# A change to a kernel

A Trainium2 kernel in raw Bass. Each change is traced through the code before it is run; then its result is given, and at the end why.

## The inputs

From the reference program:

~~~python
kernel_name = 'mk_dlrm_tower_d1_rec_r8_80fd6e'
~~~

The reference program's inputs, by name, type and shape:

~~~text
dense_ctx: float32 [2048, 16]
ids: int32 [2048, 27]
tbl_0: float32 [12500, 128]
tbl_1: float32 [1250, 128]
tbl_2: float32 [12500, 128]
tbl_3: float32 [12500, 128]
tbl_4: float32 [1250, 128]
tbl_5: float32 [1000, 128]
tbl_6: float32 [1000, 128]
tbl_7: float32 [125000, 128]
tbl_8: float32 [1000, 128]
tbl_9: float32 [1000, 128]
tbl_10: float32 [1000, 128]
tbl_11: float32 [1000, 128]
tbl_12: float32 [1000, 128]
tbl_13: float32 [1250, 128]
tbl_14: float32 [1000, 128]
tbl_15: float32 [1000, 128]
tbl_16: float32 [12500, 128]
tbl_17: float32 [1000, 128]
tbl_18: float32 [1250, 128]
tbl_19: float32 [1000, 128]
tbl_20: float32 [1250, 128]
tbl_21: float32 [1000, 128]
tbl_22: float32 [12500, 128]
tbl_23: float32 [12500, 128]
tbl_24: float32 [1000, 128]
tbl_25: float32 [12500, 128]
tbl_26: float32 [1000, 128]
W_top1: float32 [3823, 512]
b_top1: float32 [512]
W_top2: float32 [512, 256]
b_top2: float32 [256]
W_top3: float32 [256, 1]
~~~

## The kernel

This version passes the check below.

~~~python
from contextlib import ExitStack
import concourse.bass as bass
from concourse import mybir
F32 = mybir.dt.float32
F32R = mybir.dt.float32r
I32 = mybir.dt.int32
ACT = mybir.ActivationFunctionType
ALU = mybir.AluOpType
P = 128
def pair_layout(features, ctx_rows):
    deltas = (features - 1) // 2
    per_chunk = features // 3
    first_pair = features * P
    first_ctx = first_pair + features * (features - 1) // 2
    room = P - per_chunk * deltas
    ctx_in_chunk = [min(room, ctx_rows), ctx_rows - min(room, ctx_rows), 0]
    rows, taken = [], 0
    for c in range(3):
        rows.append([first_ctx + taken + k for k in range(ctx_in_chunk[c])])
        taken += ctx_in_chunk[c]
        for i in range(c * per_chunk, (c + 1) * per_chunk):
            for delta in range(1, deltas + 1):
                a, b = sorted((i, (i + delta) % features))
                rows[c].append(first_pair + a * features - a * (a + 1) // 2 + b - a - 1)
    return rows, ctx_in_chunk
def dlrm_tower(nc, ids, tables, ctx_t, w_dense, w_pairs, b1_t, w2, b2, w3, eye, out):
    B, NF = ids.shape
    D = tables[0].shape[1]
    HID1 = w_dense.shape[1]
    HID2 = w2.shape[1]
    TILES = B // P
    CTX = ctx_t.shape[0]
    assert D == P and B % P == 0 and TILES % 2 == 0 and NF % 3 == 0 and NF % 2 == 1
    assert HID1 == 512 and HID2 <= 512 and HID1 % P == 0
    pair_rows, ctx_in_chunk = pair_layout(NF, CTX)
    DELTAS = (NF - 1) // 2
    ROWS_I = NF // 3
    K_PAIR = [len(r) for r in pair_rows]
    CHUNKS = NF + 3
    C1 = HID1 // P
    QUADS = [list(range(f, min(f + 4, NF))) for f in range(0, NF, 4)]
    NQ = len(QUADS)
    QUARTERS = 4
    SLOTS = P // QUARTERS
    GROUPS = P // QUARTERS
    NB = 2
    BATCH_G = GROUPS // NB
    WRAP = DELTAS
    WIDE = NF + WRAP
    STAGES = 4
    ids_t = ids.rearrange("(t p) f -> t p f", p=P)
    out_t = out.rearrange("(t p) o -> t p o", p=P)
    pairs_d = nc.dram_tensor("pairs_dram", [QUARTERS, SLOTS, WIDE, GROUPS], F32, kind="Internal")
    pairs_rows = pairs_d.ap().rearrange("s r c g -> (s r) c g")
    with ExitStack() as ctx:
        def sb(name, shape, dt=F32):
            return ctx.enter_context(nc.sbuf_tensor(name, shape, dt))
        def pb(name, shape):
            return ctx.enter_context(nc.psum_tensor(name, shape, F32))
        def sem(name):
            return ctx.enter_context(nc.semaphore(name))
        w1_high = sb("w1_high", [P, CHUNKS, HID1], F32R)
        w1_low = sb("w1_low", [P, CHUNKS, HID1], F32R)
        w2_high = sb("w2_high", [P, C1, HID2], F32R)
        w2_low = sb("w2_low", [P, C1, HID2], F32R)
        b1_sb = sb("b1_sb", [P, C1])
        b2_rows = sb("b2_rows", [P, HID2])
        w3_rows = sb("w3_rows", [P, HID2])
        identity = sb("identity", [P, P])
        w_stage = sb("w_stage", [P, STAGES, HID1])
        idx = sb("idx", [P, 2, NF], I32)
        gathered = sb("gathered", [P, NF, D])
        emb = sb("emb", [P, P, NF])
        emb_high = sb("emb_high", [P, NF, P], F32R)
        emb_low = sb("emb_low", [P, NF, P], F32R)
        emb_high_f32 = emb_high[:].bitcast(F32)
        prod = sb("prod", [P, NF, GROUPS])
        inter = sb("inter", [P, 3, P])
        inter_high = sb("inter_high", [P, 3, P], F32R)
        inter_low = sb("inter_low", [P, 3, P], F32R)
        inter_high_f32 = inter_high[:].bitcast(F32)
        hid1 = sb("hid1", [P, HID1])
        hid1_t = hid1[:].rearrange("p (c b) -> p c b", c=C1)
        hid1_high = sb("hid1_high", [P, C1, P], F32R)
        hid1_low = sb("hid1_low", [P, C1, P], F32R)
        hid1_high_f32 = hid1_high[:].bitcast(F32)
        hid2 = sb("hid2", [P, HID2])
        y = sb("y", [P, 2, 1])
        p_hid1 = [pb(f"p_hid1_{k}", [P, HID1]) for k in range(2)]
        p_quad = [pb(f"p_quad_{k}", [P, 4, P]) for k in range(2)]
        p_prod = [pb(f"p_prod_{k}", [P, 512]) for k in range(2)]
        p_hid1_t = pb("p_hid1_t", [P, C1, P])
        p_hid2 = pb("p_hid2", [P, 512])
        consts_loaded = sem("consts_loaded")
        w_loaded = [sem(f"w_loaded_{k}") for k in range(STAGES)]
        ids_loaded = [sem(f"ids_loaded_{k}") for k in range(2)]
        quad_gathered = [sem(f"quad_gathered_{q}") for q in range(NQ)]
        prod_stored = sem("prod_stored")
        pairs_loaded = sem("pairs_loaded")
        last_pairs_loaded = sem("last_pairs_loaded")
        y_stored = sem("y_stored")
        quads_free = sem("quads_free")
        steps_reached = sem("steps_reached")
        quad_transposed = sem("quad_transposed")
        quad_used = sem("quad_used")
        prod_bank_done = sem("prod_bank_done")
        hid1_done = sem("hid1_done")
        hid1_transposed = sem("hid1_transposed")
        hid2_done = sem("hid2_done")
        w_high_done = sem("w_high_done")
        quad_copied = sem("quad_copied")
        prod_copied_act = sem("prod_copied_act")
        inter_high_done = sem("inter_high_done")
        hid1_relu_done = sem("hid1_relu_done")
        hid1_high_done = sem("hid1_high_done")
        zeroed = sem("zeroed")
        w_low_done = sem("w_low_done")
        quad_low_done = sem("quad_low_done")
        prod_copied_dve = sem("prod_copied_dve")
        inter_low_done = sem("inter_low_done")
        hid1_copied = sem("hid1_copied")
        hid1_low_done = sem("hid1_low_done")
        hid2_step = sem("hid2_step")
        y_ready = sem("y_ready")
        def wait(eng, s, value, carrier=None):
            if not isinstance(value, int) or value > 0:
                eng.wait_ge(s, value)
                if carrier is not None and not isinstance(value, int):
                    eng.sem_inc(carrier, 1)
        W1_CHUNKS = [("w1", c, P if c < NF else K_PAIR[c - NF]) for c in range(CHUNKS)]
        W2_PAIRS = [("w2", c, P) for c in range(0, C1, 2)]
        STAGED = W1_CHUNKS + W2_PAIRS
        pair_base = [sum(K_PAIR[:c]) for c in range(3)]
        PAIR_DMAS = 3 * QUARTERS + sum(1 for n in ctx_in_chunk if n)
        STORES = 2
        ALL_PARTS = [(c, s) for c in range(3) for s in range(QUARTERS)]
        LATE = 5
        CONSTS = 4
        def product_copy(b):
            src = p_prod[b][:, 0:BATCH_G * NF].rearrange("p (g c) -> p g c", c=NF)
            return prod[:, :, b * BATCH_G:(b + 1) * BATCH_G].rearrange("p c g -> p g c"), src
        def load_pairs(eng, parts, loaded):
            for c, s in parts:
                lo, i0 = ctx_in_chunk[c], c * ROWS_I
                src = bass.AP(pairs_d, ((s * SLOTS + i0) * WIDE + i0 + 1) * GROUPS,
                              [[(WIDE + 1) * GROUPS, ROWS_I], [GROUPS, DELTAS], [1, GROUPS]])
                eng.dma_start(inter[lo:lo + ROWS_I * DELTAS, c, s * GROUPS:(s + 1) * GROUPS],
                              src).then_inc(loaded, 16)
        block = ctx.enter_context(nc.Block())
        @block.sync
        def _(sp):
            def load_ids(t, par):
                sp.dma_start(idx[:, par, :], ids_t[t]).then_inc(ids_loaded[par], 16)
            def load_weight(n):
                kind, c, rows = STAGED[n]
                wait(sp, w_low_done, n - STAGES + 1, steps_reached)
                slot = n % STAGES
                if kind == "w1" and c < NF:
                    src, dst = w_dense[c * P:(c + 1) * P, :], w_stage[:, slot, :]
                elif kind == "w1":
                    src = w_pairs[pair_base[c - NF]:pair_base[c - NF] + rows, :]
                    dst = w_stage[0:rows, slot, :]
                else:
                    src = w2.rearrange("(c p) n -> p c n", p=P)[:, c:c + 2, :]
                    dst = w_stage[:, slot, :].rearrange("p (c n) -> p c n", c=2)
                sp.dma_start(dst, src).then_inc(w_loaded[slot], 16)
            def pairs_round_trip(t, parts):
                wait(sp, prod_copied_act, t + 1, steps_reached)
                wait(sp, prod_copied_dve, t + 1, steps_reached)
                wait(sp, pairs_loaded, t * (PAIR_DMAS * 16), steps_reached)
                sp.dma_start(pairs_rows[:, 0:NF, :], prod[:]).then_inc(prod_stored, 16)
                sp.dma_start(pairs_rows[:, NF:WIDE, :], prod[:, 0:WRAP, :]).then_inc(prod_stored, 16)
                wait(sp, inter_low_done, t, steps_reached)
                k = 0
                for c in range(3):
                    n = ctx_in_chunk[c]
                    if n:
                        sp.dma_start(inter[0:n, c, :],
                                     ctx_t[k:k + n, bass.ds(t * P, P)]).then_inc(pairs_loaded, 16)
                        k += n
                wait(sp, prod_stored, (t + 1) * (STORES * 16), steps_reached)
                load_pairs(sp, parts, pairs_loaded)
            def store_y(t, par):
                wait(sp, y_ready, t + 1, steps_reached)
                sp.dma_start(out_t[t], y[:, par, :]).then_inc(y_stored, 16)
            load_ids(0, 0)
            sp.dma_start(identity[:], eye).then_inc(consts_loaded, 16)
            for n in range(STAGES):
                load_weight(n)
            load_ids(1, 1)
            sp.dma_start(b1_sb[:], b1_t).then_inc(consts_loaded, 16)
            sp.dma_start(b2_rows[:], b2.partition_broadcast(P)).then_inc(consts_loaded, 16)
            sp.dma_start(w3_rows[:], w3.partition_broadcast(P)).then_inc(consts_loaded, 16)
            for n in range(STAGES, len(STAGED)):
                load_weight(n)
            def tile(t, par, more=True, parts=ALL_PARTS):
                if more:
                    wait(sp, quad_transposed, (t + 1) * NQ, steps_reached)
                    load_ids(t + 2, par)
                pairs_round_trip(t, parts)
            sp.wait_ge(zeroed, 1)
            tile(0, 0)
            with sp.Fori(0, TILES // 2 - 2) as i:
                for k in range(2):
                    tile(2 * i + 1 + k, (1 + k) % 2)
                    store_y(2 * i + k, k % 2)
            for t in range(TILES - 3, TILES - 1):
                tile(t, t % 2, more=t + 2 < TILES)
                store_y(t - 1, (t - 1) % 2)
            tile(TILES - 1, (TILES - 1) % 2, more=False, parts=ALL_PARTS[LATE:])
            store_y(TILES - 2, (TILES - 2) % 2)
            store_y(TILES - 1, (TILES - 1) % 2)
            sp.wait_ge(y_stored, TILES * 16)
        @block.gpsimd
        def _(pool):
            def gathers(t, par, loads):
                wait(pool, ids_loaded[par], loads * 16, quads_free)
                for q, quad in enumerate(QUADS):
                    wait(pool, quad_transposed, (t - 1) * NQ + q + 1, quads_free)
                    for f in quad:
                        pool.indirect_dma_start(
                            gathered[:, f, :], None, tables[f],
                            bass.IndirectOffsetOnAxis(ap=idx[:, par, f:f + 1], axis=0),
                        ).then_inc(quad_gathered[q], 16)
            gathers(0, 0, 1)
            gathers(1, 1, 1)
            with pool.Fori(1, TILES // 2) as i:
                for k in range(2):
                    gathers(2 * i + k, k, i + 1)
            pool.wait_ge(inter_low_done, TILES - 1)
            pool.wait_ge(prod_stored, TILES * (STORES * 16))
            load_pairs(pool, ALL_PARTS[:LATE], last_pairs_loaded)
        @block.scalar
        def _(act):
            def weight_high(n):
                kind, c, rows = STAGED[n]
                slot = n % STAGES
                act.wait_ge(w_loaded[slot], (n // STAGES + 1) * 16)
                if kind == "w1":
                    dst, src = w1_high[0:rows, c, :], w_stage[0:rows, slot, :]
                else:
                    dst = w2_high[:, c:c + 2, :].rearrange("p c n -> p (c n)")
                    src = w_stage[:, slot, :]
                nc.scalar.activation(dst, src, ACT.Copy).then_inc(w_high_done, 1)
            def quad_copies(t, q, par):
                f0, n = QUADS[q][0], len(QUADS[q])
                bank = p_quad[(par * NQ + q) % 2][:, 0:n, :]
                act.wait_ge(quad_transposed, t * NQ + q + 1)
                wait(act, quad_used, (t - 1) * NQ + q + 1)
                nc.scalar.activation(emb_high[:, f0:f0 + n, :], bank, ACT.Copy)
                if q == 0:
                    wait(act, prod_bank_done, t * NB)
                nc.scalar.activation(emb[:, :, f0:f0 + n].rearrange("p b f -> p f b"), bank,
                                     ACT.Copy).then_inc(quad_copied, 1)
            def copy_products(t):
                act.wait_ge(prod_bank_done, t * NB + 1)
                wait(act, prod_stored, t * (STORES * 16))
                nc.scalar.activation(*product_copy(0), ACT.Copy).then_inc(prod_copied_act, 1)
            def inter_to_high(t, by_gpsimd=0):
                act.wait_ge(pairs_loaded, (t + 1) * (PAIR_DMAS * 16) - by_gpsimd * 16)
                wait(act, last_pairs_loaded, by_gpsimd * 16)
                wait(act, hid1_done, t)
                nc.scalar.activation(inter_high[:], inter[:], ACT.Copy).then_inc(inter_high_done, 1)
            def relu1(t):
                act.wait_ge(hid1_transposed, t + 1)
                for c in range(C1):
                    nc.scalar.activation(hid1_t[:, c, :], p_hid1_t[:, c, :], ACT.Relu,
                                         bias=b1_sb[:, c:c + 1]).then_inc(hid1_relu_done, 1)
                act.wait_ge(hid1_relu_done, (t + 1) * C1)
                wait(act, hid2_done, t)
                nc.scalar.activation(hid1_high[:], hid1_t, ACT.Copy).then_inc(hid1_high_done, 1)
            def tile(t, par, first=False, final=False):
                for q in range(NQ):
                    if first:
                        for n in range(4 * q, min(4 * q + 4, NF)):
                            weight_high(n)
                    quad_copies(t, q, par)
                    if q == 4 and not first:
                        inter_to_high(t - 1)
                if first:
                    for n in range(NF, len(STAGED)):
                        weight_high(n)
                if not first and not final:
                    relu1(t - 1)
                copy_products(t)
                if final:
                    relu1(t - 1)
            act.wait_ge(consts_loaded, CONSTS * 16)
            act.wait_ge(zeroed, 1)
            tile(0, 0, first=True)
            tile(1, 1)
            tile(2, 0)
            with act.Fori(0, TILES // 2 - 2) as i:
                for k in range(2):
                    tile(2 * i + 3 + k, (1 + k) % 2)
            tile(TILES - 1, (TILES - 1) % 2, final=True)
            inter_to_high(TILES - 1, by_gpsimd=LATE)
            relu1(TILES - 1)
        @block.vector
        def _(dve):
            def weight_low(n):
                kind, c, rows = STAGED[n]
                slot = n % STAGES
                dve.wait_ge(w_high_done, n + 1)
                if kind == "w1":
                    dst, src = w1_low[0:rows, c, :], w_stage[0:rows, slot, :]
                    high = w1_high[:].bitcast(F32)[0:rows, c, :]
                else:
                    dst = w2_low[:, c:c + 2, :].rearrange("p c n -> p (c n)")
                    src = w_stage[:, slot, :]
                    high = w2_high[:].bitcast(F32)[:, c:c + 2, :].rearrange("p c n -> p (c n)")
                nc.vector.tensor_tensor(dst, src, high, ALU.subtract).then_inc(w_low_done, 1)
            def quad_low(t, q, par):
                f0, n = QUADS[q][0], len(QUADS[q])
                dve.wait_ge(quad_copied, t * NQ + q + 1)
                wait(dve, quad_used, (t - 1) * NQ + q + 1)
                nc.vector.tensor_tensor(emb_low[:, f0:f0 + n, :], p_quad[(par * NQ + q) % 2][:, 0:n, :],
                                        emb_high_f32[:, f0:f0 + n, :], ALU.subtract).then_inc(quad_low_done, 1)
            def copy_products(t):
                dve.wait_ge(prod_bank_done, t * NB + 2)
                wait(dve, prod_stored, t * (STORES * 16))
                nc.vector.tensor_copy(*product_copy(1)).then_inc(prod_copied_dve, 1)
            def inter_to_low(t):
                dve.wait_ge(inter_high_done, t + 1)
                nc.vector.tensor_tensor(inter_low[:], inter[:], inter_high_f32, ALU.subtract).then_inc(inter_low_done, 1)
            def copy_hid1(t, par):
                dve.wait_ge(hid1_done, t + 1)
                wait(dve, hid1_low_done, t)
                nc.vector.tensor_copy(hid1[:], p_hid1[par][:]).then_inc(hid1_copied, 1)
            def hid1_to_low(t):
                dve.wait_ge(hid1_high_done, t + 1)
                nc.vector.tensor_tensor(hid1_low[:], hid1_t, hid1_high_f32, ALU.subtract).then_inc(hid1_low_done, 1)
            def layer3(t, par):
                dve.wait_ge(hid2_done, t + 1)
                nc.vector.tensor_tensor(hid2[:], p_hid2[:, 0:HID2], b2_rows[:], ALU.add).then_inc(hid2_step, 1)
                dve.wait_ge(hid2_step, 2 * t + 1)
                nc.vector.tensor_scalar(hid2[:], hid2[:], 0.0, None, ALU.max).then_inc(hid2_step, 1)
                dve.wait_ge(hid2_step, 2 * t + 2)
                wait(dve, y_stored, (t - 1) * 16)
                nc.vector.tensor_tensor_reduce(out=hid2[:], in0=hid2[:], in1=w3_rows[:], scale=1.0, scalar=0.0,
                                               op0=ALU.mult, op1=ALU.add, accum_out=y[:, par, :]).then_inc(y_ready, 1)
            def tile(t, par, first=False, second=False, final=False):
                for q in range(NQ):
                    if first:
                        for n in range(4 * q, min(4 * q + 4, NF)):
                            weight_low(n)
                    quad_low(t, q, par)
                    if first:
                        continue
                    if q == 1 and not second:
                        layer3(t - 2, par)
                    if q == 4:
                        inter_to_low(t - 1)
                    if q == 5 and not final:
                        copy_hid1(t - 1, (par + 1) % 2)
                if first:
                    for n in range(NF, len(STAGED)):
                        weight_low(n)
                if not first and not final:
                    hid1_to_low(t - 1)
                copy_products(t)
                if final:
                    copy_hid1(t - 1, (par + 1) % 2)
                    hid1_to_low(t - 1)
            for bank in p_prod:
                nc.vector.memset(bank[:], 0.0)
            nc.vector.memset(inter[:], 0.0).then_inc(zeroed, 1)
            dve.wait_ge(zeroed, 1)
            dve.wait_ge(consts_loaded, CONSTS * 16)
            tile(0, 0, first=True)
            tile(1, 1, second=True)
            for t in range(2, 5):
                tile(t, t % 2)
            with dve.Fori(0, TILES // 2 - 3) as i:
                for k in range(2):
                    tile(2 * i + 5 + k, (1 + k) % 2)
            tile(TILES - 1, (TILES - 1) % 2, final=True)
            last = TILES - 1
            inter_to_low(last)
            layer3(last - 1, (last - 1) % 2)
            copy_hid1(last, last % 2)
            hid1_to_low(last)
            layer3(last, last % 2)
        @block.tensor
        def _(pe):
            def transpose_quad(t, q, par):
                n = len(QUADS[q])
                pe.wait_ge(quad_gathered[q], (t + 1) * (n * 16))
                wait(pe, quad_low_done, t * NQ + q - 1)
                for k, f in enumerate(QUADS[q]):
                    last = nc.tensor.transpose(p_quad[(par * NQ + q) % 2][:, k, :], gathered[:, f, :], identity[:])
                last.then_inc(quad_transposed, 1)
            def three_passes(dst, high, low, w_high, w_low, start, stop):
                nc.tensor.matmul(dst, high, w_high, start=start, stop=False)
                nc.tensor.matmul(dst, high, w_low, start=False, stop=False)
                return nc.tensor.matmul(dst, low, w_high, start=False, stop=stop)
            def layer1_feature(f, par, first):
                if first:
                    pe.wait_ge(w_low_done, f + 1)
                return three_passes(p_hid1[par][:], emb_high[:, f, :], emb_low[:, f, :],
                                    w1_high[:, f, :], w1_low[:, f, :], f == 0, False)
            def layer1_quad(t, q, par, first):
                if q == 0:
                    wait(pe, hid1_copied, t - 1)
                pe.wait_ge(quad_low_done, t * NQ + q + 1)
                for f in QUADS[q]:
                    last = layer1_feature(f, par, first)
                last.then_inc(quad_used, 1)
            def layer1_pairs(t, par):
                pe.wait_ge(inter_low_done, t + 1)
                for c in range(3):
                    k = K_PAIR[c]
                    last = three_passes(p_hid1[par][:], inter_high[0:k, c, :], inter_low[0:k, c, :],
                                        w1_high[0:k, NF + c, :], w1_low[0:k, NF + c, :], False, c == 2)
                last.then_inc(hid1_done, 1)
            def transpose_hid1(t):
                pe.wait_ge(hid1_copied, t + 1)
                wait(pe, hid1_relu_done, t * C1)
                for c in range(C1):
                    last = nc.tensor.transpose(p_hid1_t[:, c, :], hid1[:, c * P:(c + 1) * P], identity[:])
                last.then_inc(hid1_transposed, 1)
            def layer2(t):
                pe.wait_ge(hid1_low_done, t + 1)
                wait(pe, y_ready, t)
                for c in range(C1):
                    last = three_passes(p_hid2[:, 0:HID2], hid1_high[:, c, :], hid1_low[:, c, :],
                                        w2_high[:, c, :], w2_low[:, c, :], c == 0, c == C1 - 1)
                last.then_inc(hid2_done, 1)
            def pair_products(t, first):
                pe.wait_ge(quad_copied, (t + 1) * NQ)
                if first:
                    pe.wait_ge(zeroed, 1)
                for b in range(NB):
                    if b == 0:
                        wait(pe, prod_copied_act, t)
                    else:
                        wait(pe, prod_copied_dve, t)
                    for k in range(BATCH_G):
                        for s in range(QUARTERS):
                            x = emb[:, s * GROUPS + b * BATCH_G + k, :]
                            last = nc.tensor.matmul(p_prod[b][s * SLOTS:s * SLOTS + NF, k * NF:(k + 1) * NF],
                                                    x, x, start=True, stop=True)
                    last.then_inc(prod_bank_done, 1)
            def tile(t, par, first=False):
                other = (par + 1) % 2
                if first:
                    layer1_quad(t, 0, par, first)
                for q in range(1, NQ):
                    transpose_quad(t, q, par)
                    if q > 1 or not first:
                        layer1_quad(t, q - 1, par, first)
                    if q == 5 and not first:
                        layer1_pairs(t - 1, other)
                if not first:
                    transpose_hid1(t - 1)
                pair_products(t, first)
                transpose_quad(t + 1, 0, other)
                layer1_quad(t, NQ - 1, par, first)
                if not first:
                    layer2(t - 1)
            def last_tile(t, par):
                for q in range(1, 4):
                    transpose_quad(t, q, par)
                    layer1_quad(t, q - 1, par, False)
                transpose_quad(t, 4, par)
                transpose_quad(t, 5, par)
                pe.wait_ge(quad_low_done, t * NQ + 4)
                for f in QUADS[3][:2]:
                    layer1_feature(f, par, False)
                transpose_quad(t, 6, par)
                for f in QUADS[3][2:]:
                    layer1_feature(f, par, False)
                pair_products(t, False)
                layer1_pairs(t - 1, (par + 1) % 2)
                for q in range(4, NQ - 1):
                    layer1_quad(t, q, par, False)
                transpose_hid1(t - 1)
                layer1_quad(t, NQ - 1, par, False)
                layer2(t - 1)
            pe.wait_ge(consts_loaded, CONSTS * 16)
            transpose_quad(0, 0, 0)
            tile(0, 0, first=True)
            pe.wait_ge(w_low_done, len(STAGED))
            tile(1, 1)
            tile(2, 0)
            with pe.Fori(0, TILES // 2 - 2) as i:
                for k in range(2):
                    tile(2 * i + 3 + k, (1 + k) % 2)
            last_tile(TILES - 1, (TILES - 1) % 2)
            last = TILES - 1
            layer1_pairs(last, last % 2)
            transpose_hid1(last)
            layer2(last)
N_TABLES = 27
def kernel(**inputs):
    import numpy as np
    import concourse.bacc as bacc
    from concourse.bass_utils import run_bass_kernel_spmd
    nc = bacc.Bacc("TRN2", target_bir_lowering=False, num_devices=1)
    w1 = np.asarray(inputs["W_top1"])
    dense_ctx = np.asarray(inputs["dense_ctx"])
    pair_rows, _ = pair_layout(N_TABLES, dense_ctx.shape[1])
    pair_rows = np.array([r for chunk in pair_rows for r in chunk])
    arrays = {
        "ids": np.asarray(inputs["ids"]),
        "ctx_t": np.ascontiguousarray(dense_ctx.T),
        "w_dense": np.ascontiguousarray(w1[:N_TABLES * P]),
        "w_pairs": np.ascontiguousarray(w1[pair_rows]),
        "b1_t": np.ascontiguousarray(np.asarray(inputs["b_top1"]).reshape(-1, P).T),
        "w2": np.asarray(inputs["W_top2"]),
        "b2": np.asarray(inputs["b_top2"]),
        "w3": np.asarray(inputs["W_top3"]).reshape(-1),
        "eye": np.eye(P, dtype=np.float32),
    }
    for f in range(N_TABLES):
        arrays[f"tbl_{f}"] = np.asarray(inputs[f"tbl_{f}"])
    arrays = {k + "_dram": np.ascontiguousarray(v) for k, v in arrays.items()}
    aps = {k[:-5]: nc.dram_tensor(k, v.shape, mybir.dt.from_np(v.dtype), kind="ExternalInput").ap()
           for k, v in arrays.items()}
    out = nc.dram_tensor("out_dram", (dense_ctx.shape[0], 1), F32, kind="ExternalOutput").ap()
    dlrm_tower(nc, aps["ids"], [aps[f"tbl_{f}"] for f in range(N_TABLES)], aps["ctx_t"], aps["w_dense"],
               aps["w_pairs"], aps["b1_t"], aps["w2"], aps["b2"], aps["w3"], aps["eye"], out)
    r = run_bass_kernel_spmd(nc, [arrays], core_ids=[0])
    return r.results[0]["out_dram"]
~~~

## The check

Each version is built for the chip and then run in the instruction-level simulator with its race detector on. The run must end, and the outputs must be finite and agree with the reference within bounds. A version can fail by a data race, a semaphore race, a deadlock, NaN or inf, wrong values, a read of memory that it has not written, or a refusal by the build. The simulator fills memory that was never written with NaN and refuses most reads of bytes that still belong to an earlier tile. The race detector takes semaphore waits and drains, with what follows from them, as order. Queue order serves between TensorE's matmuls and transposes, except in the row-tile case below; on another engine it does not order a compute instruction's write after an earlier compute instruction's read, whatever the distance. It also counts as data races, when nothing orders them, two engines on one PSUM bank and 32-partition quadrant, reads included; two matmuls from different row tiles of one tiling mode into one bank and quadrant; and two Pool instructions in which different Q7 cores both read or both write the same 16 partitions, the cores being counted from each operand's start partition. A wait on an engine's compute instruction covers its earlier compute instructions. Most reads of SBUF or PSUM bytes last written under another tensor's name are refused, padding included.

## Change 1, to the kernel above

~~~diff
--- before.py
+++ after.py
@@ -96,8 +96,9 @@
         ids_loaded = [sem(f"ids_loaded_{k}") for k in range(2)]
         quad_gathered = [sem(f"quad_gathered_{q}") for q in range(NQ)]
         prod_stored = sem("prod_stored")
+        wrap_stored = sem("wrap_stored")
         pairs_loaded = sem("pairs_loaded")
-        last_pairs_loaded = sem("last_pairs_loaded")
+        last_chunk_loaded = [sem(f"last_chunk_{c}_loaded") for c in range(3)]
         y_stored = sem("y_stored")
         quads_free = sem("quads_free")
         steps_reached = sem("steps_reached")
@@ -108,6 +109,7 @@
         hid1_transposed = sem("hid1_transposed")
         hid2_done = sem("hid2_done")
         w_high_done = sem("w_high_done")
+        quad_high_done = sem("quad_high_done")
         quad_copied = sem("quad_copied")
         prod_copied_act = sem("prod_copied_act")
         inter_high_done = sem("inter_high_done")
@@ -120,7 +122,7 @@
         inter_low_done = sem("inter_low_done")
         hid1_copied = sem("hid1_copied")
         hid1_low_done = sem("hid1_low_done")
-        hid2_step = sem("hid2_step")
+        bias2_done = sem("bias2_done")
         y_ready = sem("y_ready")
         def wait(eng, s, value, carrier=None):
             if not isinstance(value, int) or value > 0:
@@ -131,16 +133,14 @@
         W2_PAIRS = [("w2", c, P) for c in range(0, C1, 2)]
         STAGED = W1_CHUNKS + W2_PAIRS
         pair_base = [sum(K_PAIR[:c]) for c in range(3)]
-        PAIR_DMAS = 3 * QUARTERS + sum(1 for n in ctx_in_chunk if n)
-        STORES = 2
-        ALL_PARTS = [(c, s) for c in range(3) for s in range(QUARTERS)]
-        LATE = 5
+        CTX_DMAS = sum(1 for n in ctx_in_chunk if n)
+        PAIR_DMAS = 3 * QUARTERS + CTX_DMAS
         CONSTS = 4
         def product_copy(b):
             src = p_prod[b][:, 0:BATCH_G * NF].rearrange("p (g c) -> p g c", c=NF)
             return prod[:, :, b * BATCH_G:(b + 1) * BATCH_G].rearrange("p c g -> p g c"), src
-        def load_pairs(eng, parts, loaded):
-            for c, s in parts:
+        def load_pairs(eng, c, loaded):
+            for s in range(QUARTERS):
                 lo, i0 = ctx_in_chunk[c], c * ROWS_I
                 src = bass.AP(pairs_d, ((s * SLOTS + i0) * WIDE + i0 + 1) * GROUPS,
                               [[(WIDE + 1) * GROUPS, ROWS_I], [GROUPS, DELTAS], [1, GROUPS]])
@@ -164,12 +164,13 @@
                     src = w2.rearrange("(c p) n -> p c n", p=P)[:, c:c + 2, :]
                     dst = w_stage[:, slot, :].rearrange("p (c n) -> p c n", c=2)
                 sp.dma_start(dst, src).then_inc(w_loaded[slot], 16)
-            def pairs_round_trip(t, parts):
+            def store_products(t):
                 wait(sp, prod_copied_act, t + 1, steps_reached)
                 wait(sp, prod_copied_dve, t + 1, steps_reached)
                 wait(sp, pairs_loaded, t * (PAIR_DMAS * 16), steps_reached)
                 sp.dma_start(pairs_rows[:, 0:NF, :], prod[:]).then_inc(prod_stored, 16)
-                sp.dma_start(pairs_rows[:, NF:WIDE, :], prod[:, 0:WRAP, :]).then_inc(prod_stored, 16)
+                sp.dma_start(pairs_rows[:, NF:WIDE, :], prod[:, 0:WRAP, :]).then_inc(wrap_stored, 16)
+            def load_ctx(t):
                 wait(sp, inter_low_done, t, steps_reached)
                 k = 0
                 for c in range(3):
@@ -178,8 +179,6 @@
                         sp.dma_start(inter[0:n, c, :],
                                      ctx_t[k:k + n, bass.ds(t * P, P)]).then_inc(pairs_loaded, 16)
                         k += n
-                wait(sp, prod_stored, (t + 1) * (STORES * 16), steps_reached)
-                load_pairs(sp, parts, pairs_loaded)
             def store_y(t, par):
                 wait(sp, y_ready, t + 1, steps_reached)
                 sp.dma_start(out_t[t], y[:, par, :]).then_inc(y_stored, 16)
@@ -193,11 +192,16 @@
             sp.dma_start(w3_rows[:], w3.partition_broadcast(P)).then_inc(consts_loaded, 16)
             for n in range(STAGES, len(STAGED)):
                 load_weight(n)
-            def tile(t, par, more=True, parts=ALL_PARTS):
+            def tile(t, par, more=True):
                 if more:
                     wait(sp, quad_transposed, (t + 1) * NQ, steps_reached)
                     load_ids(t + 2, par)
-                pairs_round_trip(t, parts)
+                store_products(t)
+                load_ctx(t)
+                wait(sp, prod_stored, (t + 1) * 16, steps_reached)
+                wait(sp, wrap_stored, (t + 1) * 16, steps_reached)
+                for c in range(3):
+                    load_pairs(sp, c, pairs_loaded)
             sp.wait_ge(zeroed, 1)
             tile(0, 0)
             with sp.Fori(0, TILES // 2 - 2) as i:
@@ -207,7 +211,12 @@
             for t in range(TILES - 3, TILES - 1):
                 tile(t, t % 2, more=t + 2 < TILES)
                 store_y(t - 1, (t - 1) % 2)
-            tile(TILES - 1, (TILES - 1) % 2, more=False, parts=ALL_PARTS[LATE:])
+            load_ctx(TILES - 1)
+            store_products(TILES - 1)
+            sp.wait_ge(prod_stored, TILES * 16)
+            sp.wait_ge(wrap_stored, TILES * 16)
+            load_pairs(sp, 1, last_chunk_loaded[1])
+            load_pairs(sp, 2, last_chunk_loaded[2])
             store_y(TILES - 2, (TILES - 2) % 2)
             store_y(TILES - 1, (TILES - 1) % 2)
             sp.wait_ge(y_stored, TILES * 16)
@@ -228,8 +237,8 @@
                 for k in range(2):
                     gathers(2 * i + k, k, i + 1)
             pool.wait_ge(inter_low_done, TILES - 1)
-            pool.wait_ge(prod_stored, TILES * (STORES * 16))
-            load_pairs(pool, ALL_PARTS[:LATE], last_pairs_loaded)
+            pool.wait_ge(prod_stored, TILES * 16)
+            load_pairs(pool, 0, last_chunk_loaded[0])
         @block.scalar
         def _(act):
             def weight_high(n):
@@ -247,18 +256,26 @@
                 bank = p_quad[(par * NQ + q) % 2][:, 0:n, :]
                 act.wait_ge(quad_transposed, t * NQ + q + 1)
                 wait(act, quad_used, (t - 1) * NQ + q + 1)
-                nc.scalar.activation(emb_high[:, f0:f0 + n, :], bank, ACT.Copy)
+                nc.scalar.activation(emb_high[:, f0:f0 + n, :], bank, ACT.Copy).then_inc(quad_high_done, 1)
                 if q == 0:
                     wait(act, prod_bank_done, t * NB)
                 nc.scalar.activation(emb[:, :, f0:f0 + n].rearrange("p b f -> p f b"), bank,
                                      ACT.Copy).then_inc(quad_copied, 1)
+            def quad_copies_whole_first(t, q, par):
+                f0, n = QUADS[q][0], len(QUADS[q])
+                bank = p_quad[(par * NQ + q) % 2][:, 0:n, :]
+                act.wait_ge(quad_transposed, t * NQ + q + 1)
+                nc.scalar.activation(emb[:, :, f0:f0 + n].rearrange("p b f -> p f b"), bank,
+                                     ACT.Copy).then_inc(quad_copied, 1)
+                act.wait_ge(quad_used, (t - 1) * NQ + q + 1)
+                nc.scalar.activation(emb_high[:, f0:f0 + n, :], bank, ACT.Copy).then_inc(quad_high_done, 1)
             def copy_products(t):
                 act.wait_ge(prod_bank_done, t * NB + 1)
-                wait(act, prod_stored, t * (STORES * 16))
+                wait(act, prod_stored, t * 16)
+                wait(act, wrap_stored, t * 16)
                 nc.scalar.activation(*product_copy(0), ACT.Copy).then_inc(prod_copied_act, 1)
-            def inter_to_high(t, by_gpsimd=0):
-                act.wait_ge(pairs_loaded, (t + 1) * (PAIR_DMAS * 16) - by_gpsimd * 16)
-                wait(act, last_pairs_loaded, by_gpsimd * 16)
+            def inter_to_high(t):
+                act.wait_ge(pairs_loaded, (t + 1) * (PAIR_DMAS * 16))
                 wait(act, hid1_done, t)
                 nc.scalar.activation(inter_high[:], inter[:], ACT.Copy).then_inc(inter_high_done, 1)
             def relu1(t):
@@ -269,12 +286,26 @@
                 act.wait_ge(hid1_relu_done, (t + 1) * C1)
                 wait(act, hid2_done, t)
                 nc.scalar.activation(hid1_high[:], hid1_t, ACT.Copy).then_inc(hid1_high_done, 1)
+            def last_inter_to_high(t):
+                act.wait_ge(pairs_loaded, (t * PAIR_DMAS + CTX_DMAS) * 16)
+                act.wait_ge(hid1_done, t)
+                for c in range(3):
+                    act.wait_ge(last_chunk_loaded[c], QUARTERS * 16)
+                    nc.scalar.activation(inter_high[:, c, :], inter[:, c, :], ACT.Copy).then_inc(inter_high_done, 1)
+            def last_relu1(t):
+                for c in range(C1):
+                    act.wait_ge(hid1_transposed, t + 1 + c // (C1 // 2))
+                    nc.scalar.activation(hid1_t[:, c, :], p_hid1_t[:, c, :], ACT.Relu,
+                                         bias=b1_sb[:, c:c + 1]).then_inc(hid1_relu_done, 1)
             def tile(t, par, first=False, final=False):
                 for q in range(NQ):
                     if first:
                         for n in range(4 * q, min(4 * q + 4, NF)):
                             weight_high(n)
-                    quad_copies(t, q, par)
+                    if final and q == NQ - 1:
+                        quad_copies_whole_first(t, q, par)
+                    else:
+                        quad_copies(t, q, par)
                     if q == 4 and not first:
                         inter_to_high(t - 1)
                 if first:
@@ -294,8 +325,8 @@
                 for k in range(2):
                     tile(2 * i + 3 + k, (1 + k) % 2)
             tile(TILES - 1, (TILES - 1) % 2, final=True)
-            inter_to_high(TILES - 1, by_gpsimd=LATE)
-            relu1(TILES - 1)
+            last_inter_to_high(TILES - 1)
+            last_relu1(TILES - 1)
         @block.vector
         def _(dve):
             def weight_low(n):
@@ -312,13 +343,15 @@
                 nc.vector.tensor_tensor(dst, src, high, ALU.subtract).then_inc(w_low_done, 1)
             def quad_low(t, q, par):
                 f0, n = QUADS[q][0], len(QUADS[q])
+                dve.wait_ge(quad_high_done, t * NQ + q + 1)
                 dve.wait_ge(quad_copied, t * NQ + q + 1)
                 wait(dve, quad_used, (t - 1) * NQ + q + 1)
                 nc.vector.tensor_tensor(emb_low[:, f0:f0 + n, :], p_quad[(par * NQ + q) % 2][:, 0:n, :],
                                         emb_high_f32[:, f0:f0 + n, :], ALU.subtract).then_inc(quad_low_done, 1)
             def copy_products(t):
                 dve.wait_ge(prod_bank_done, t * NB + 2)
-                wait(dve, prod_stored, t * (STORES * 16))
+                wait(dve, prod_stored, t * 16)
+                wait(dve, wrap_stored, t * 16)
                 nc.vector.tensor_copy(*product_copy(1)).then_inc(prod_copied_dve, 1)
             def inter_to_low(t):
                 dve.wait_ge(inter_high_done, t + 1)
@@ -330,15 +363,39 @@
             def hid1_to_low(t):
                 dve.wait_ge(hid1_high_done, t + 1)
                 nc.vector.tensor_tensor(hid1_low[:], hid1_t, hid1_high_f32, ALU.subtract).then_inc(hid1_low_done, 1)
+            def last_inter_to_low(t):
+                for c in range(3):
+                    dve.wait_ge(inter_high_done, t + 1 + c)
+                    nc.vector.tensor_tensor(inter_low[:, c, :], inter[:, c, :], inter_high_f32[:, c, :],
+                                            ALU.subtract).then_inc(inter_low_done, 1)
+            def last_copy_hid1(t, par):
+                dve.wait_ge(hid1_done, t + 1)
+                dve.wait_ge(hid1_low_done, t)
+                half = HID1 // 2
+                for h in range(2):
+                    nc.vector.tensor_copy(hid1[:, h * half:(h + 1) * half],
+                                          p_hid1[par][:, h * half:(h + 1) * half]).then_inc(hid1_copied, 1)
+            def last_hid1_split(t):
+                dve.wait_ge(hid2_done, t)
+                for c in range(C1):
+                    dve.wait_ge(hid1_relu_done, t * C1 + c + 1)
+                    nc.vector.tensor_copy(hid1_high[:, c, :], hid1_t[:, c, :]).then_inc(hid1_high_done, 1)
+                    dve.wait_ge(hid1_high_done, t + 1 + c)
+                    nc.vector.tensor_tensor(hid1_low[:, c, :], hid1_t[:, c, :], hid1_high_f32[:, c, :],
+                                            ALU.subtract).then_inc(hid1_low_done, 1)
+            def bias2(t):
+                dve.wait_ge(hid2_done, t + 1)
+                wait(dve, y_ready, t)
+                nc.vector.tensor_tensor(hid2[:], p_hid2[:, 0:HID2], b2_rows[:], ALU.add).then_inc(bias2_done, 1)
+            def dot_w3(t, par):
+                dve.wait_ge(bias2_done, t + 1)
+                wait(dve, y_stored, (t - 1) * 16)
+                nc.vector.scalar_tensor_tensor(out=hid2[:], in0=hid2[:], scalar=0.0, in1=w3_rows[:],
+                                               op0=ALU.max, op1=ALU.mult,
+                                               accum_out=y[:, par, :]).then_inc(y_ready, 1)
             def layer3(t, par):
-                dve.wait_ge(hid2_done, t + 1)
-                nc.vector.tensor_tensor(hid2[:], p_hid2[:, 0:HID2], b2_rows[:], ALU.add).then_inc(hid2_step, 1)
-                dve.wait_ge(hid2_step, 2 * t + 1)
-                nc.vector.tensor_scalar(hid2[:], hid2[:], 0.0, None, ALU.max).then_inc(hid2_step, 1)
-                dve.wait_ge(hid2_step, 2 * t + 2)
-                wait(dve, y_stored, (t - 1) * 16)
-                nc.vector.tensor_tensor_reduce(out=hid2[:], in0=hid2[:], in1=w3_rows[:], scale=1.0, scalar=0.0,
-                                               op0=ALU.mult, op1=ALU.add, accum_out=y[:, par, :]).then_inc(y_ready, 1)
+                bias2(t)
+                dot_w3(t, par)
             def tile(t, par, first=False, second=False, final=False):
                 for q in range(NQ):
                     if first:
@@ -376,10 +433,11 @@
                     tile(2 * i + 5 + k, (1 + k) % 2)
             tile(TILES - 1, (TILES - 1) % 2, final=True)
             last = TILES - 1
-            inter_to_low(last)
-            layer3(last - 1, (last - 1) % 2)
-            copy_hid1(last, last % 2)
-            hid1_to_low(last)
+            last_inter_to_low(last)
+            last_copy_hid1(last, last % 2)
+            bias2(last - 1)
+            last_hid1_split(last)
+            dot_w3(last - 1, (last - 1) % 2)
             layer3(last, last % 2)
         @block.tensor
         def _(pe):
@@ -406,23 +464,26 @@
                 for f in QUADS[q]:
                     last = layer1_feature(f, par, first)
                 last.then_inc(quad_used, 1)
-            def layer1_pairs(t, par):
-                pe.wait_ge(inter_low_done, t + 1)
+            def layer1_pairs(t, par, by_chunk=False):
                 for c in range(3):
+                    if by_chunk or c == 0:
+                        pe.wait_ge(inter_low_done, t + 1 + c)
                     k = K_PAIR[c]
                     last = three_passes(p_hid1[par][:], inter_high[0:k, c, :], inter_low[0:k, c, :],
                                         w1_high[0:k, NF + c, :], w1_low[0:k, NF + c, :], False, c == 2)
                 last.then_inc(hid1_done, 1)
-            def transpose_hid1(t):
-                pe.wait_ge(hid1_copied, t + 1)
+            def transpose_hid1(t, parts=1):
                 wait(pe, hid1_relu_done, t * C1)
+                for part in range(parts):
+                    pe.wait_ge(hid1_copied, t + 1 + part)
+                    for c in range(part * C1 // parts, (part + 1) * C1 // parts):
+                        last = nc.tensor.transpose(p_hid1_t[:, c, :], hid1[:, c * P:(c + 1) * P], identity[:])
+                    last.then_inc(hid1_transposed, 1)
+            def layer2(t, by_chunk=False):
+                wait(pe, bias2_done, t)
                 for c in range(C1):
-                    last = nc.tensor.transpose(p_hid1_t[:, c, :], hid1[:, c * P:(c + 1) * P], identity[:])
-                last.then_inc(hid1_transposed, 1)
-            def layer2(t):
-                pe.wait_ge(hid1_low_done, t + 1)
-                wait(pe, y_ready, t)
-                for c in range(C1):
+                    if by_chunk or c == 0:
+                        pe.wait_ge(hid1_low_done, t + 1 + c)
                     last = three_passes(p_hid2[:, 0:HID2], hid1_high[:, c, :], hid1_low[:, c, :],
                                         w2_high[:, c, :], w2_low[:, c, :], c == 0, c == C1 - 1)
                 last.then_inc(hid2_done, 1)
@@ -459,24 +520,31 @@
                 if not first:
                     layer2(t - 1)
             def last_tile(t, par):
-                for q in range(1, 4):
+                def features(q, ks):
+                    pe.wait_ge(quad_low_done, t * NQ + q + 1)
+                    for k in ks:
+                        last = layer1_feature(QUADS[q][k], par, False)
+                    return last
+                for q in range(1, 5):
                     transpose_quad(t, q, par)
-                    layer1_quad(t, q - 1, par, False)
-                transpose_quad(t, 4, par)
+                    if q < 4:
+                        layer1_quad(t, q - 1, par, False)
+                features(3, [0, 1, 2])
                 transpose_quad(t, 5, par)
-                pe.wait_ge(quad_low_done, t * NQ + 4)
-                for f in QUADS[3][:2]:
-                    layer1_feature(f, par, False)
+                features(3, [3])
+                features(4, [0, 1])
                 transpose_quad(t, 6, par)
-                for f in QUADS[3][2:]:
-                    layer1_feature(f, par, False)
+                features(4, [2])
                 pair_products(t, False)
                 layer1_pairs(t - 1, (par + 1) % 2)
-                for q in range(4, NQ - 1):
-                    layer1_quad(t, q, par, False)
+                features(4, [3])
                 transpose_hid1(t - 1)
-                layer1_quad(t, NQ - 1, par, False)
+                layer1_quad(t, 5, par, False)
+                layer1_quad(t, 6, par, False)
+                layer1_pairs(t, par, by_chunk=True)
+                transpose_hid1(t, parts=2)
                 layer2(t - 1)
+                layer2(t, by_chunk=True)
             pe.wait_ge(consts_loaded, CONSTS * 16)
             transpose_quad(0, 0, 0)
             tile(0, 0, first=True)
@@ -487,10 +555,6 @@
                 for k in range(2):
                     tile(2 * i + 3 + k, (1 + k) % 2)
             last_tile(TILES - 1, (TILES - 1) % 2)
-            last = TILES - 1
-            layer1_pairs(last, last % 2)
-            transpose_hid1(last)
-            layer2(last)
 N_TABLES = 27
 def kernel(**inputs):
     import numpy as np
~~~

### Trace

1. The diff, hunk by hunk.
- Semaphores: `wrap_stored`, `quad_high_done`, `bias2_done` and `last_chunk_loaded[0..2]` are new. `last_pairs_loaded` and `hid2_step` go.
- Constants: `CTX_DMAS` is added, `STORES`, `ALL_PARTS` and `LATE` go, and `load_pairs` takes one chunk.
- SP: the round trip is split into `store_products` and `load_ctx`. The last tile runs ctx, then store, then chunks 1 and 2.
- Pool: loads chunk 0 after `prod_stored`, without a wait for `wrap_stored`.
- ACT: `quad_high_done` increments, `quad_copies_whole_first`, `last_inter_to_high` (per chunk), `last_relu1` (bank `p_hid1_t`, per block).
- DVE: extra wait in `quad_low`; `last_inter_to_low`, `last_copy_hid1` (halves), `last_hid1_split`, `bias2`, `dot_w3`.
- PE: `layer1_pairs` and `layer2` by chunk, `transpose_hid1` in parts, `last_tile` reordered to include the tail.

2. Stores and wrap. With 27 features, DELTAS is 13, ROWS_I is 9 and WIDE is 40. Does Pool's chunk 0 read the wrap columns without waiting for `wrap_stored`? It has rows i = 0..8 and columns i+1..i+13, so the highest is 21, below 27. Only columns under `prod_stored` are read. Chunk 1 reaches 17+13 = 30, and SP waits for both semaphores before it. The full 16 is awaited each time, as the Trainium skill's DMA page requires for landed data.

3. Last-tile count of `pairs_loaded`. Let t = TILES-1. `load_ctx` now adds its 16s before `store_products` waits for `pairs_loaded` at t·PAIR_DMAS·16. Could ctx increments stand in for earlier loads? `load_ctx` first waits for `inter_low_done` ≥ t. That follows `inter_high_done` ≥ t, which follows ACT's wait for t·PAIR_DMAS·16. All earlier loads have therefore landed before ctx is issued, so no substitution is possible. `inter_low_done` = t comes from DVE's q == 4 step in the last tile and does not need this tile's store, so no cycle arises.

4. Inter chunks of the last tile. ACT waits for (t·PAIR_DMAS + CTX_DMAS)·16, `hid1_done` ≥ t, then 64 on each `last_chunk_loaded[c]`, which is four DMAs of 16. DVE waits for t+1+c and PE for t+1+c. The overwritten `inter_high` and `inter_low` were last read by `layer1_pairs(t-1)`, covered by `hid1_done` ≥ t. Rows without data keep the initial zero.

5. Quad copies. For q = 6 of the last tile, emb is written first and `quad_copied` is incremented while ACT will read the bank again. May DVE enter the bank then? `dve.wait_ge(quad_high_done, t * NQ + q + 1)` holds it until the second copy. PE reuses a quad bank only after `quad_low_done`, which follows both copies. In the ordinary order both waits are met too.

6. The order in `last_tile`. Quads 3 and 4 are consumed through `features`, and neither increments `quad_used`; no later wait needs those counts, since ACT and DVE use only (t-1)·NQ+q+1. Transposing quad 6 needs `quad_low_done` at t·NQ+5, produced by DVE's quad 4 with no dependence on PE's later work. `layer2(t-1)` now follows `transpose_hid1(t, parts=2)`. DVE reaches `last_copy_hid1` after `hid1_to_low(t-1)`, which does not need `layer2(t-1)`; its `bias2(t-1)` comes after both halves. That chain runs.

7. Halved hid1 on SBUF. DVE writes hid1 columns 0..255, giving `hid1_copied` = t+1, then 256..511, giving t+2. PE part 0 reads 0..255 and part 1 reads 256..511. ACT's relu of c = 0, 1 writes columns 0..255 after part 0 has read them. No bytes are shared with part 1.

8. Halved hid1 on PSUM. `p_hid1_t` is `pb("p_hid1_t", [P, C1, P])`: 4·128·4 = 2048 bytes per partition, exactly one bank, on all four quadrants. The PE sequence is:
- wait `hid1_relu_done` ≥ t·4, once, before the loop;
- part 0: wait `hid1_copied` ≥ t+1, transposes c = 0, 1, `last.then_inc(hid1_transposed, 1)` to t+1;
- part 1: wait `hid1_copied` ≥ t+2, transposes c = 2, 3 into the same bank, increment to t+2.

ACT runs `act.wait_ge(hid1_transposed, t + 1 + c // (C1 // 2))`: for c = 0 and 1 the value is t+1, for c = 2 and 3 it is t+2. So ACT reads `p_hid1_t[:, 0, :]` as soon as part 0 is done.

Does anything keep PE's part 1 away until ACT has finished blocks 0 and 1? Its only new wait is `hid1_copied` ≥ t+2, a DVE copy that depends on `hid1_done` and `hid1_low_done`, not on the new relu. Does anything keep ACT's c = 0 until part 1 is done? It needs only t+1. Neither direction is ordered. The columns differ, yet the Trainium skill's PSUM page makes bank and quadrant the unit of conflict, including TensorE writes with ScalarE reads of disjoint columns. The ordinary path had one increment after all four transposes, so ACT never met PE there.

9. Layer 2 tail. `last_hid1_split` waits for `hid2_done` ≥ t before overwriting `hid1_high`. `layer2(t)` waits for `bias2_done` ≥ t, so DVE has left `p_hid2`. PE takes `hid1_low_done` t+1+c per block, each after its `hid1_high` block. `bias2(last)` waits for `y_ready` ≥ last before rewriting hid2. In `dot_w3`, max with 0 then the product with `w3_rows` keeps the relu and the dot product. The two SBUF inputs start at partition 0.

10. Weighing. The counts, ring order and SBUF reuse hold. The one fault is in the last tile: PE transposes of blocks 2 and 3 against ACT relu reads of blocks 0 and 1, in the one bank of `p_hid1_t`. It is unordered on every schedule, and DVE's second half-copy normally releases part 1 about when ACT starts. The forecast is a data race, a PSUM bank conflict.

Verdict before the run: it fails with a data race (chance of passing: 4 in 100).

### Result

The version failed with a data race.

~~~text
PsumBankConflict: PSUM bank conflict (core 0): Activation READ(p_hid1_t) and the earlier PE WRITE(p_hid1_t) both use PSUM bank 6, partitions 0-31, and nothing orders them: the earlier instruction is PE instruction #4152 and engine Activation is only synchronized with PE instructions through #4150.
Prior Instruction I-3506 :  PE Matmult out=[dt.float32@p_hid1_t_set+384:[[512, 128], [1, 128]]] in=[dt.float32@identity_set:[[128, 128], [1, 128]], dt.float32@hid1_set+384:[[512, 128], [1, 128]]] start_tensor_calc=True stop_tensor_calc=True is_transpose=True tile_size=(128, 128) tile_position=(0, 0)  update:S[hid1_transposed]++1
Current Instruction I-1160 : ACT Activation wait:S[hid1_transposed]>=16 out=[dt.float32@hid1_set:[[512, 128], [1, 128]]] in=[dt.float32@p_hid1_t_set:[[512, 128], [1, 128]], dt.float32@b1_sb_set:[[4, 128], [1, 1]], 1, 0] func=ActivationFunctionType.Relu  update:S[hid1_relu_done]++1
~~~

## Trying a fix

Step 8 found this fault: PE #4152 is the block 3 transpose (`hid1_set+384`), while ACT's `hid1_transposed` wait of 16 covers PE only through #4150, block 1. A repair must order them or separate their banks; moving part 1 to idle `p_quad[0]` keeps the early relu.

~~~diff
--- before.py
+++ after.py
@@ -296,5 +296,6 @@
                 for c in range(C1):
                     act.wait_ge(hid1_transposed, t + 1 + c // (C1 // 2))
-                    nc.scalar.activation(hid1_t[:, c, :], p_hid1_t[:, c, :], ACT.Relu,
+                    bank = p_hid1_t if c < C1 // 2 else p_quad[0]
+                    nc.scalar.activation(hid1_t[:, c, :], bank[:, c, :], ACT.Relu,
                                          bias=b1_sb[:, c:c + 1]).then_inc(hid1_relu_done, 1)
             def tile(t, par, first=False, final=False):
@@ -477,6 +478,7 @@
                 for part in range(parts):
                     pe.wait_ge(hid1_copied, t + 1 + part)
+                    bank = p_hid1_t if part == 0 else p_quad[0]
                     for c in range(part * C1 // parts, (part + 1) * C1 // parts):
-                        last = nc.tensor.transpose(p_hid1_t[:, c, :], hid1[:, c * P:(c + 1) * P], identity[:])
+                        last = nc.tensor.transpose(bank[:, c, :], hid1[:, c * P:(c + 1) * P], identity[:])
                     last.then_inc(hid1_transposed, 1)
             def layer2(t, by_chunk=False):
~~~

Part 1 now writes `p_quad[0]` while ACT reads `p_hid1_t`, and ACT enters `p_quad[0]` only at `hid1_transposed` t+2. That bank is free: PE has waited for `quad_low_done` of quads 5 and 6, which follows both ACT copies, and no later quad is transposed. Space and counts stay as they were. The remaining risk is a fault in the `last_hid1_split` and layer 2 tail that this stop hid; steps 7 and 9 trace that tail as ordered. Chance of passing: 91 in 100.

The patched version passed the check.

The run confirms that the two parts no longer meet in one bank, and that the `last_hid1_split` and layer 2 tail holds in the simulator; the patched version was not run on a chip. The patch cures the fault and adds no wait. It gives up no overlap, only borrows `p_quad[0]`. Another place to mend is the wait in `last_relu1`: `t + 2` for every block would lose the early relu.

## Why change 1 failed

The deciding rule, bank by quadrant whatever the columns, is on the Trainium skill's PSUM page. Before the change one increment followed all four transposes, and the next tile's transposes waited for `hid1_relu_done`, so neither side could meet the other in `p_hid1_t`. That page measured `PSUM_COLLISION` for this pairing, at disjoint columns too, so on a chip an overlap in time can raise the error and spoil the relu's input; this kernel on a chip: not run.

The trace in hindsight. The forecast was right, and step 8 decided it: it gave the one-bank size, the two increments, the early relu and the missing order both ways. Step 10's timing, that the second half-copy "normally releases part 1 about when ACT starts", is a guess that no printed line supports; the finding does not need it. The pass of the patched version settles, for the simulator, the doubts closed in steps 2 to 7 and 9, since the patch leaves the wrap, chunk, count and split lines as they were, and its transposes and relus use the same `hid1` columns in the same order.

To carry over. When a change signals part of a group of TensorE writes earlier so that another engine can start reading, check whether the remaining writes go to the same PSUM bank and quadrant. Disjoint columns do not separate the accesses of two engines, reads included; a different bank, a different quadrant or a wait does.
